# A change to a kernel

A Trainium2 kernel in raw Bass. Each change is traced through the code before it is run; then its result is given, and at the end why.

## The inputs

From the reference program:

~~~python
kernel_name = 'mk_conv_preact_d2_conv_nchw256_r4_49d22c'
~~~

The reference program's inputs, by name, type and shape:

~~~text
x: float32 [8, 64, 16, 16]
L0_conv_w_off: float32 [27, 64, 3, 3]
L0_conv_b_off: float32 [27]
L0_conv_w_conv: float32 [64, 576]
L1_conv_W: float32 [64, 64]
L1_conv_b: float32 [64]
~~~

## The kernel

This version passes the check below.

~~~python
from contextlib import ExitStack
import numpy as np
import concourse.bass as bass
from concourse import mybir
F32 = mybir.dt.float32
ALU = mybir.AluOpType
ACT = mybir.ActivationFunctionType
AX = mybir.AxisListType
B, C, H, W = 8, 64, 16, 16
N = H * W
TAPS = 9
PAIRS = B // 2
HALF = N // 2
TILES = 4
LOW = 5
PADR, PADC = H + 4, W + 2
GROUP = 4
RING = 3
REACH = 2
EPS_GN = 1e-5
EPS_NORM2 = 1e-8 ** 2
OFFC = 32
def constants():
    p = np.arange(128)
    ident = np.eye(128)
    average = (p[:, None] // 2 == p[None, :] // 2) * 0.5
    ones = (p[:, None] // C == p[None, :] // C) * 1.0
    row = p[:, None] // W
    cy = np.concatenate([8 * j + row - np.arange(H) for j in range(2)], 1)
    cy_window = row % 4 + REACH - np.arange(8)
    cx = (p[:, None] % W) - np.arange(W)
    power = np.full((128, PAIRS), -0.5)
    return np.concatenate([ident, average, power, ones, cy, cy_window, cx], 1).astype(np.float32)
def run_pairs(nc, general, far, y_sb, stored, x, w_off, b_off, w_conv, w1, b1, consts, out):
    BLOCKS = 2 if general else 1
    ROWS = 8 * BLOCKS
    BLOCK_ROWS = [2, 10] if general else [0, 4, 8, 12]
    SLOTS = TILES * TAPS * BLOCKS
    GROUPS = SLOTS // GROUP
    S_BUFS = 1 if general else 2
    POOL_TILE = 2
    DVE_GROUPS = (1, 4, 7, 10, 13, 16) if general else (7,)
    way = "general_" if general else ""
    ctx = ExitStack()
    with ctx:
        def sb(name, shape):
            return ctx.enter_context(nc.sbuf_tensor(way + name, shape, F32))
        def sem(name):
            return ctx.enter_context(nc.semaphore(way + name))
        x_sb = sb("x_sb", [128, PAIRS, N])
        x1_sb = sb("x1_sb", [128, PAIRS, N])
        table = sb("table", [128, consts.shape[1]])
        woff_nat = sb("woff_nat", [27, 2, C * TAPS])
        wconv_nat = sb("wconv_nat", [C, LOW, 2, C])
        w1_nat = sb("w1_nat", [C, 2, C])
        boff_col = sb("boff_col", [128, 1])
        b1_col = sb("b1_col", [128, 1])
        woff_T = sb("woff_T", [128, TAPS, 2 * OFFC])
        wconv_T = sb("wconv_T", [128, LOW, C])
        w1_T = sb("w1_T", [128, 128])
        gpad = sb("gpad", [128, 2, PADR, PADC])
        grows = sb("grows", [128, 2, PADR, W])
        conv_sb = sb("conv_sb", [128, 128])
        hats = sb("hats", [128, 2, 2, 2 * TAPS * (ROWS + W)])
        mask = sb("mask", [128, 2, TILES, TAPS])
        S = sb("S", [128, S_BUFS, TILES * TAPS, BLOCKS * 128])
        ST = sb("ST", [128, 2, TILES * TAPS, BLOCKS, 128])
        xT = sb("xT", [128, 2, len(BLOCK_ROWS), 128])
        sampled = sb("sampled", [128, 2, 2, LOW, N])
        g2 = sb("g2", [128, 2, N])
        g2_sq = sb("g2_sq", [128, N])
        inv_norm2 = sb("inv_norm2", [128, N])
        norm2 = sb("norm2", [128, N])
        inv_pixel = sb("inv_pixel", [128, 4])
        b1_rows = sb("b1_rows", [128, 2, C])
        t_scaled = sb("t_scaled", [128, N])
        tT = sb("tT", [128, 2, 128])
        sim = sb("sim", [128, 2, 2, N])
        sim2 = sb("sim2", [128, 2, 2, N])
        stats6 = sb("stats6", [128, 2, PAIRS, 6])
        mv = sb("mv", [128, 2, PAIRS, 2])
        gmv = sb("gmv", [128, 2, PAIRS, 2])
        gdiff = sb("gdiff", [128, 2, PAIRS])
        var = sb("var", [128, 2, PAIRS])
        rstd = sb("rstd", [128, 2, PAIRS])
        shift = sb("shift", [128, 2, PAIRS])
        warm = sb("warm", [128, 1])
        warm_w = ctx.enter_context(nc.sbuf_tensor(way + "warm_w", [128, N], mybir.dt.bfloat16))
        reach = sb("reach", [128, PAIRS + 2])
        ident = table[:, 0:128]
        average = table[:, 128:256]
        minus_half = table[:, 256:256 + PAIRS]
        early = 256 + PAIRS
        ones_block = table[:, early:early + 128]
        late = table[:, early + 128:]
        cy = late[:, 0:32].rearrange("p (j r) -> p j r", j=2)
        cy_window = late[:, 32:40]
        cx = late[:, 40:40 + W]
        ring = [ctx.enter_context(nc.psum_tensor(way + f"ring{i}", [128, 512], F32)) for i in range(RING)]
        samp_ps = ctx.enter_context(nc.psum_tensor(way + "samp_ps", [128, 2, 512], F32))
        out_ps = ctx.enter_context(nc.psum_tensor(way + "out_ps", [128, 512], F32))
        prep_ps = ctx.enter_context(nc.psum_tensor(way + "prep_ps", [128, 512], F32))
        att_ps = ctx.enter_context(nc.psum_tensor(way + "att_ps", [128, 512], F32))
        x_in = [sem(f"x_in{k}") for k in range(PAIRS)]
        table_in, table_rest_in, woff_in, wrest_in, bias_in, b1_in = sem("table_in"), sem("table_rest_in"), sem("woff_in"), sem("wrest_in"), sem("bias_in"), sem("b1_in")
        zeroed, warm_zeroed = sem("zeroed"), sem("warm_zeroed")
        w_turned, woff_ready, wrest_ready = sem("w_turned"), sem("woff_ready"), sem("wrest_ready")
        gn_own = [sem("gn1_own"), sem("gn2_own")]
        gn_mv = [sem("gn1_mv"), sem("gn2_mv")]
        gn_group = [sem("gn1_group"), sem("gn2_group")]
        gn_var = [sem("gn1_var"), sem("gn2_var")]
        gn_rstd = [sem("gn1_rstd"), sem("gn2_rstd")]
        gn_shift = [sem("gn1_shift"), sem("gn2_shift")]
        g_ready = [sem("g1_ready"), sem("g2_ready")]
        rows_ready, conv_done, conv_out, off_turned = sem("rows_ready"), sem("conv_done"), sem("conv_out"), sem("off_turned")
        dist_ready, mask_ready, abs_ready, hats_ready, hy_masked = (
            sem("dist_ready"), sem("mask_ready"), sem("abs_ready"), sem("hats_ready"), sem("hy_masked"))
        xT_done, xT_out = sem("xT_done"), sem("xT_out")
        S_dve, S_pool = sem("S_dve"), sem("S_pool")
        ring_full, ring_act, ring_dve = sem("ring_full"), sem("ring_act"), sem("ring_dve")
        samp_done, samp_out = sem("samp_done"), sem("samp_out")
        out_done, x1_ready = sem("out_done"), sem("x1_ready")
        sq_ready, norm_t_done, norm2_ready, inv_ready, t_ready = (
            sem("sq_ready"), sem("norm_t_done"), sem("norm2_ready"), sem("inv_ready"), sem("t_ready"))
        tT_done, tT_out = sem("tT_done"), sem("tT_out")
        sim2_ready, sim2_last, att_done, y_own, y_ready = (
            sem("sim2_ready"), sem("sim2_last"), sem("att_done"), sem("y_own"), sem("y_ready"))
        inv_spread, inv_kept, b1_rows_in = sem("inv_spread"), sem("inv_kept"), sem("b1_rows_in")
        reach_own, reach_ready, reach_turned, far_set = sem("reach_own"), sem("reach_ready"), sem("reach_turned"), sem("far_set")
        GN1_FIRST, GN1_REST = (0, 0, 0, 1), (0, 1, 1, PAIRS)
        def gn2(k):
            return (1, k, k, k + 1)
        def group_ps(part):
            ps, n = (prep_ps if part == GN1_FIRST else att_ps), part[3] - part[2]
            return ps[:, 0:2 * n].rearrange("p (k s) -> p k s", s=2)
        items = []
        def tile_of_group(g):
            return (GROUP * g + GROUP - 1) // (TAPS * BLOCKS)
        def last_group(tile):
            return ((tile + 1) * TAPS * BLOCKS - 1) // GROUP
        for k in range(PAIRS + 1):
            for tile in range(TILES):
                if k < PAIRS:
                    items += [("turn", k, g) for g in range(GROUPS) if tile_of_group(g) == tile]
                if tile == 3 and k >= 1:
                    items += [("sim", k - 1, n) for n in range(4 if k == PAIRS else 2)]
        index = {item: i for i, item in enumerate(items)}
        by_dve = [item[0] == "turn" and item[2] in DVE_GROUPS for item in items]
        def emptied_by(engine_is_dve, i):
            return sum(1 for j in range(i + 1) if by_dve[j] == engine_is_dve)
        def wait_emptied(eng, i):
            eng.wait_ge(ring_dve if by_dve[i] else ring_act, emptied_by(by_dve[i], i))
        def wait_emptied_up_to(eng, i):
            for is_dve, s in ((False, ring_act), (True, ring_dve)):
                if emptied_by(is_dve, i):
                    eng.wait_ge(s, emptied_by(is_dve, i))
        def S_count(k, tile, on_pool):
            return sum(1 for n in range(TILES * k + tile + 1) if (n % TILES == POOL_TILE) == on_pool)
        def hats_of(k, j):
            h = hats[:, k % 2, j, :]
            return (h[:, 0:2 * TAPS * ROWS].rearrange("p (s r) -> p s r", r=ROWS),
                    h[:, 2 * TAPS * ROWS:].rearrange("p (s c) -> p s c", c=W))
        def halves(k):
            return [(0,), (1,)] if k == 0 else [(0, 1)]
        def hats_count(k, j):
            return j + 1 if k == 0 else k + 2
        def S_part(k, tile):
            hy, hx = hats_of(k, tile // 2)
            s, of_s = slice(TAPS * (tile % 2), TAPS * (tile % 2) + TAPS), slice(TAPS * tile, TAPS * tile + TAPS)
            return (S[:, k % S_BUFS, of_s, :].rearrange("p s (r c) -> p s r c", c=W),
                    hy[:, s, :].unsqueeze(3).to_broadcast([128, TAPS, ROWS, W]),
                    hx[:, s, :].unsqueeze(2).to_broadcast([128, TAPS, ROWS, W]))
        def image(k):
            return gpad[:, k % 2, 2:2 + H, 1:1 + W]
        block = ctx.enter_context(nc.Block())
        @block.sync
        def _(sp):
            if general:
                sp.wait_ge(stored, 16 * PAIRS)
            pair = lambda a, k: a[2 * k:2 * k + 2].rearrange("b c h w -> (b c) (h w)")
            sp.dma_start(x_sb[:, 0, :], pair(x, 0)).then_inc(x_in[0], 16)
            sp.dma_start(woff_nat[:], w_off.rearrange("o c a b -> o (c a b)").unsqueeze(1).to_broadcast([27, 2, C * TAPS])).then_inc(woff_in, 16)
            sp.wait_ge(zeroed, 1)
            for g in range(4):
                sp.dma_start(boff_col[OFFC * g:OFFC * g + 27, :], b_off.rearrange("(a b) -> a b", b=1)).then_inc(bias_in, 16)
            for k in range(1, PAIRS):
                sp.dma_start(x_sb[:, k, :], pair(x, k)).then_inc(x_in[k], 16)
            first = (LOW - 1) * C
            sp.dma_start(wconv_nat[:, :, 1, :], w_conv[:, first:].rearrange("o (t c) -> o t c", c=C)).then_inc(wrest_in, 16)
            sp.dma_start(w1_nat[:], w1.unsqueeze(1).to_broadcast([C, 2, C])).then_inc(wrest_in, 16)
            for h in range(2):
                sp.dma_start(b1_col[C * h:C * h + C, :], b1.rearrange("(a b) -> a b", b=1)).then_inc(b1_in, 16)
            sp.dma_start(b1_rows[:], b1.unsqueeze(0).unsqueeze(0).to_broadcast([128, 2, C])).then_inc(b1_rows_in, 16)
            for k in range(PAIRS):
                sp.wait_ge(y_ready, k + 1)
                sp.dma_start(pair(out, k), y_sb[:, k, :]).then_inc(stored, 16)
            if general:
                sp.wait_ge(stored, 2 * 16 * PAIRS)
        @block.gpsimd
        def _(pool):
            nc.gpsimd.memset(boff_col[:], 0.0).then_inc(zeroed, 1)
            nc.gpsimd.memset(warm[:], 0.0).then_inc(zeroed, 1)
            nc.gpsimd.memset(woff_T[:], 0.0).then_inc(zeroed, 1)
            nc.gpsimd.memset(gpad[:], 0.0).then_inc(zeroed, 1)
            nc.gpsimd.memset(grows[:], 0.0).then_inc(zeroed, 1)
            nc.gpsimd.memset(wconv_T[:, 0, :], 0.0).then_inc(zeroed, 1)
            nc.gpsimd.memset(w1_T[:], 0.0).then_inc(zeroed, 1)
            def power(part):
                i, n, lo, hi = part
                pool.wait_ge(gn_var[i], n + 1)
                if part == GN1_FIRST:
                    pool.wait_ge(table_in, 16)
                nc.gpsimd.tensor_tensor(rstd[:, i, lo:hi], var[:, i, lo:hi], minus_half[:, lo:hi], ALU.pow).then_inc(gn_rstd[i], 1)
            def multiply(k, tile):
                pool.wait_ge(hy_masked, hats_count(k, tile // 2))
                if k >= S_BUFS:
                    pool.wait_ge(ring_full, index["turn", k - S_BUFS, last_group(tile)] + 1)
                o, a, b = S_part(k, tile)
                nc.gpsimd.tensor_tensor(o, a, b, ALU.mult).then_inc(S_pool, 1)
            def mask_rows(k):
                for js in halves(k):
                    pool.wait_ge(hats_ready, hats_count(k, js[-1]))
                    hy = hats[:, k % 2, js[0]:js[-1] + 1, 0:2 * TAPS * ROWS].rearrange("p j (s r) -> p j s r", r=ROWS)
                    m = mask[:, k % 2, 2 * js[0]:2 * js[-1] + 2].rearrange("p (j t) s -> p j (t s)", t=2)
                    nc.gpsimd.tensor_tensor(hy, hy, m.unsqueeze(3).to_broadcast([128, len(js), 2 * TAPS, ROWS]),
                                            ALU.mult).then_inc(hy_masked, 1)
            def square(k):
                for b in range(2):
                    wait_emptied(pool, index["sim", k, b])
                    if k >= 1:
                        pool.wait_ge(att_done, k)
                    nc.gpsimd.tensor_tensor(sim2[:, b], sim[:, b], sim[:, b], ALU.mult).then_inc(sim2_ready, 1)
            power(GN1_FIRST)
            power(GN1_REST)
            mask_rows(0)
            multiply(0, POOL_TILE)
            for k in range(PAIRS + 1):
                if k >= 1:
                    power(gn2(k - 1))
                if k + 1 < PAIRS:
                    mask_rows(k + 1)
                if 1 <= k < PAIRS:
                    square(k - 1)
                if k + 1 < PAIRS:
                    multiply(k + 1, POOL_TILE)
        @block.tensor
        def _(pe):
            def warm_up(n, ps):
                for _ in range(n):
                    pe.matmul(ps, warm_w[:, 0:128], warm_w[:, 0:ps.shape[1]], start=True, stop=True)
            def turn_weights():
                pe.wait_ge(woff_in, 16)
                for t in range(TAPS):
                    warm_up(1, out_ps[:, 0:128])
                    mm = pe.transpose(att_ps[:, OFFC * t:OFFC * t + 27], woff_nat[:, :, t:C * TAPS:TAPS], ident[0:27, 0:27])
                mm.then_inc(w_turned, 1)
            def turn_more_weights():
                pe.wait_ge(wrest_in, 48)
                for t in range(LOW):
                    pe.transpose(samp_ps[:, 0, C * t:C * t + C], wconv_nat[:, t, :, :].rearrange("o h c -> o (h c)"), ident[0:C, 0:C])
                pe.transpose(samp_ps[:, 0, C * LOW:C * LOW + C], w1_nat[:].rearrange("o h c -> o (h c)"), ident[0:C, 0:C]).then_inc(w_turned, 1)
            def group_means(part):
                i, n, lo, hi = part
                pe.wait_ge(gn_mv[i], hi - lo if i == 0 and n == 0 else hi)
                if part == GN1_REST:
                    pe.wait_ge(woff_ready, 2)
                if part == gn2(0):
                    pe.wait_ge(gn_var[0], 2)
                if i == 1 and n >= 1:
                    pe.wait_ge(y_own, n)
                pe.matmul(group_ps(part), average, mv[:, i, lo:hi, :], start=True, stop=True).then_inc(gn_group[i], 1)
            def convolve(k):
                pe.wait_ge(g_ready[0], k + 1)
                if k == 0:
                    pe.wait_ge(woff_ready, 2)
                if k >= 1:
                    pe.wait_ge(xT_out, k)
                for t in range(TAPS):
                    for j in range(2):
                        r, c = 8 * j + 1 + t // 3, t % 3
                        mm = pe.matmul(prep_ps[64 * j:64 * j + 64, 0:HALF], woff_T[:, t, :],
                                       gpad[:, k % 2, r:r + 8, c:c + W], start=(t == 0), stop=(t == TAPS - 1))
                mm.then_inc(conv_done, 1)
            def turn_offsets(k):
                pe.wait_ge(conv_out, k + 1)
                pe.transpose(prep_ps[:, 128:256], conv_sb[:], ident).then_inc(off_turned, 1)
            def turn_image(k):
                pe.wait_ge(dist_ready, 4 * (k + 1))
                if not general:
                    pe.wait_ge(reach_own, k + 1)
                pe.wait_ge(rows_ready, k + 1)
                for w, r in enumerate(BLOCK_ROWS):
                    mm = pe.transpose(prep_ps[:, 128 * w:128 * w + 128],
                                      grows[:, k % 2, r:r + 8, :].rearrange("p r c -> p (r c)"), ident)
                mm.then_inc(xT_done, 1)
            def turn(k, tile):
                for g in range(GROUPS):
                    if tile_of_group(g) != tile:
                        continue
                    i = index["turn", k, g]
                    pe.wait_ge(S_pool if tile == POOL_TILE else S_dve, S_count(k, tile, tile == POOL_TILE))
                    if i >= RING:
                        wait_emptied(pe, i - RING)
                    for n in range(GROUP):
                        s, w = divmod(GROUP * g + n, BLOCKS)
                        mm = pe.transpose(ring[i % RING][:, 128 * n:128 * n + 128],
                                          S[:, k % S_BUFS, s, 128 * w:128 * w + 128], ident)
                    mm.then_inc(ring_full, 1)
            def sample(k, tile):
                j, b = divmod(tile, 2)
                wait_emptied_up_to(pe, index["turn", k, last_group(tile)])
                pe.wait_ge(xT_out, k + 1)
                if k == 0 and tile == 0:
                    pe.wait_ge(wrest_ready, 1)
                if TILES * k + tile >= 1:
                    pe.wait_ge(samp_out, TILES * k + tile)
                for a in range(2):
                    for w in range(BLOCKS):
                        for h in range(2):
                            s = TAPS * tile + (LOW - 1) * h
                            mm = pe.matmul(samp_ps[64 * h:64 * h + 64, a, 0:LOW * 64], xT[:, k % 2, w if general else 2 * j + a, C * b:C * b + C],
                                           ST[:, k % 2, s:s + LOW, w, 64 * a:64 * a + 64],
                                           start=(w == 0), stop=(w == BLOCKS - 1))
                mm.then_inc(samp_done, 1)
            def project(k):
                pe.wait_ge(samp_out, TILES * (k + 1))
                if k >= 1:
                    pe.wait_ge(x1_ready, k)
                for t in range(LOW):
                    for b in range(2):
                        mm = pe.matmul(out_ps[64 * b:64 * b + 64, 0:N], wconv_T[:, t, :], sampled[:, k % 2, b, t, :],
                                       start=(t == 0), stop=(t == LOW - 1))
                mm.then_inc(out_done, 1)
            def norms_and_t(k):
                pe.wait_ge(g_ready[1], k + 1)
                pe.matmul(att_ps[:, N:2 * N], w1_T[:], g2[:, k % 2, :], start=True, stop=True)
                pe.wait_ge(sq_ready, k + 1)
                if k == 0:
                    pe.wait_ge(table_rest_in, 16)
                pe.matmul(att_ps[:, 0:N], ones_block, g2_sq[:], start=True, stop=True).then_inc(norm_t_done, 1)
            def norms_and_t_last():
                g, sq = g2[:, (PAIRS - 1) % 2, :], g2_sq[:]
                pe.wait_ge(g_ready[1], PAIRS)
                for m in range(2):
                    pe.matmul(att_ps[:, 128 * m:128 * m + 128], g[:, 128 * m:128 * m + 128], w1_T[:], start=True, stop=True)
                pe.wait_ge(sq_ready, PAIRS)
                for m in range(2):
                    mm = pe.matmul(att_ps[:, N + 128 * m:N + 128 * m + 128], sq[:, 128 * m:128 * m + 128], ones_block, start=True, stop=True)
                mm.then_inc(norm_t_done, 1)
            def spread_inverse():
                pe.wait_ge(inv_ready, PAIRS)
                pe.wait_ge(t_ready, PAIRS)
                for m in range(2):
                    for b in range(2):
                        mm = pe.matmul(att_ps[64 * b:64 * b + 64, 128 * m:128 * m + 128],
                                       inv_pixel[:, 2 * m + b:2 * m + b + 1].to_broadcast([128, 64]), ident, start=True, stop=True)
                mm.then_inc(inv_spread, 1)
            def turn_t(k):
                pe.wait_ge(t_ready, k + 1)
                for m in range(2):
                    mm = pe.transpose(att_ps[:, 128 * m:128 * m + 128], t_scaled[:, 128 * m:128 * m + 128], ident)
                mm.then_inc(tT_done, 1)
            def similarities(k):
                for b in range(2):
                    i = index["sim", k, b]
                    wait_emptied(pe, i - RING)
                    for m in range(2):
                        g = g2[64 * b:64 * b + 64, k % 2, :]
                        mm = pe.matmul(ring[i % RING][:, N * m:N * m + N], g[:, 128 * m:128 * m + 128], g,
                                       start=True, stop=True)
                    mm.then_inc(ring_full, 1)
            def similarities_last():
                for n in range(4):
                    b, m = divmod(n, 2)
                    i = index["sim", PAIRS - 1, n]
                    wait_emptied(pe, i - RING)
                    g = g2[64 * b:64 * b + 64, (PAIRS - 1) % 2, :]
                    pe.matmul(ring[i % RING][:, 0:N], g[:, 128 * m:128 * m + 128], g, start=True, stop=True).then_inc(ring_full, 1)
            def attend(k):
                pe.wait_ge(tT_out, k + 1)
                if k < PAIRS - 1:
                    pe.wait_ge(sim2_ready, 2 * k + 2)
                else:
                    pe.wait_ge(inv_kept, 1)
                for m in range(2):
                    if k == PAIRS - 1:
                        pe.wait_ge(sim2_last, 3 + m)
                    for b in range(2):
                        mm = pe.matmul(att_ps[64 * b:64 * b + 64, N:2 * N], tT[:, m, 64 * b:64 * b + 64],
                                       sim2[:, b, m, :], start=(m == 0), stop=(m == 1))
                mm.then_inc(att_done, 1)
            def turn_reach():
                pe.wait_ge(reach_ready, 1)
                pe.wait_ge(xT_out, PAIRS)
                pe.transpose(prep_ps[0:1, 0:128], reach[:, PAIRS:PAIRS + 1], ident).then_inc(reach_turned, 1)
            pe.wait_ge(warm_zeroed, 1)
            warm_up(14, out_ps[:, 0:N])
            pe.wait_ge(table_in, 16)
            group_means(GN1_FIRST)
            turn_weights()
            warm_up(6, out_ps[:, 0:N])
            convolve(0)
            group_means(GN1_REST)
            turn_offsets(0)
            turn_more_weights()
            warm_up(6, out_ps[:, 0:N])
            turn_image(0)
            warm_up(4, out_ps[:, 0:N])
            turn(0, 0)
            for k in range(PAIRS + 1):
                main, after = k < PAIRS, k >= 1
                ahead = k + 1 < PAIRS
                if ahead and k >= 1:
                    convolve(k + 1)
                if main:
                    turn(k, 1)
                if ahead and k == 0:
                    convolve(k + 1)
                if k == PAIRS:
                    warm_up(10, samp_ps[:, 0, 0:N])
                if after:
                    group_means(gn2(k - 1))
                if main:
                    sample(k, 0)
                if k == PAIRS:
                    warm_up(17, samp_ps[:, 0, 0:N])
                if main:
                    turn(k, 2)
                if ahead:
                    turn_offsets(k + 1)
                if main:
                    sample(k, 1)
                    turn(k, 3)
                if k == PAIRS:
                    norms_and_t_last()
                elif after:
                    norms_and_t(k - 1)
                if main:
                    sample(k, 2)
                if ahead:
                    turn_image(k + 1)
                if k == PAIRS - 1 and not general:
                    turn_reach()
                if k == PAIRS:
                    similarities_last()
                    spread_inverse()
                    warm_up(4, samp_ps[:, 0, 0:N])
                elif after:
                    similarities(k - 1)
                    turn_t(k - 1)
                if main:
                    sample(k, 3)
                if ahead:
                    turn(k + 1, 0)
                if after:
                    attend(k - 1)
                if main:
                    project(k)
        @block.scalar
        def _(act):
            act.dma_start(table[:, 0:early], consts[:, 0:early]).then_inc(table_in, 16)
            act.dma_start(table[:, early:], consts[:, early:]).then_inc(table_rest_in, 16)
            act.wait_ge(zeroed, 2)
            nc.scalar.activation(warm[:], warm[:], ACT.Sigmoid)
            act.dma_start(wconv_nat[:, :, 0, :], w_conv[:, 0:LOW * C].rearrange("o (t c) -> o t c", c=C)).then_inc(wrest_in, 16)
            act.wait_ge(w_turned, 1)
            act.wait_ge(zeroed, 3)
            turned = att_ps[64:128, 0:TAPS * OFFC].rearrange("p (t o) -> p t o", o=OFFC)[:, :, 0:27]
            nc.scalar.copy(woff_T[64:128, :, OFFC:OFFC + 27], turned).then_inc(woff_ready, 1)
            def normalised_rows(k):
                act.wait_ge(gn_shift[0], 1 if k == 0 else 2)
                if k == 0:
                    act.wait_ge(zeroed, 5)
                if k >= 2:
                    act.wait_ge(xT_done, k - 1)
                nc.scalar.activation(grows[:, k % 2, 2:2 + H, :].rearrange("p r c -> p (r c)"), x_sb[:, k, :], ACT.Identity,
                                     bias=shift[:, 0, k:k + 1], scale=rstd[:, 0, k:k + 1]).then_inc(rows_ready, 1)
            def conv_bias(k):
                act.wait_ge(conv_done, k + 1)
                if k == 0:
                    act.wait_ge(bias_in, 64)
                if k >= 1:
                    act.wait_ge(off_turned, k)
                nc.scalar.activation(conv_sb[:], prep_ps[:, 0:HALF], ACT.Identity, bias=boff_col[:, 0:1]).then_inc(conv_out, 1)
            def weights_out():
                act.wait_ge(w_turned, 2)
                act.wait_ge(zeroed, 7)
                nc.scalar.copy(wconv_T[:, 1:LOW, :], samp_ps[:, 0, C:C * LOW].rearrange("p (t o) -> p t o", o=C))
                nc.scalar.copy(wconv_T[0:64, 0, :], samp_ps[0:64, 0, 0:C])
                nc.scalar.copy(w1_T[0:64, 0:64], samp_ps[0:64, 0, C * LOW:C * LOW + C])
                nc.scalar.copy(w1_T[64:128, 64:128], samp_ps[64:128, 0, C * LOW:C * LOW + C]).then_inc(wrest_ready, 1)
            def make_mask(k):
                act.wait_ge(off_turned, k + 1)
                offs = prep_ps[:, 128:256].rearrange("p (t o) -> p t o", o=OFFC)
                nc.scalar.activation(mask[:, k % 2], offs[:, :, 2 * TAPS:3 * TAPS], ACT.Sigmoid).then_inc(mask_ready, 1)
            def image_out(k):
                act.wait_ge(xT_done, k + 1)
                if k >= 2:
                    act.wait_ge(samp_done, TILES * (k - 1))
                n = len(BLOCK_ROWS) * 128
                nc.scalar.copy(xT[:, k % 2].rearrange("p w c -> p (w c)"), prep_ps[:, 0:n]).then_inc(xT_out, 1)
            def groups_out(k, tile):
                for g in range(GROUPS):
                    if tile_of_group(g) != tile or g in DVE_GROUPS:
                        continue
                    i = index["turn", k, g]
                    act.wait_ge(ring_full, i + 1)
                    if k >= 2:
                        act.wait_ge(samp_done, TILES * (k - 1))
                    dst = ST[:, k % 2].rearrange("p s w q -> p (s w q)")[:, 512 * g:512 * g + 512]
                    nc.scalar.copy(dst, ring[i % RING][:]).then_inc(ring_act, 1)
            def sampled_out(k, tile):
                j, b = divmod(tile, 2)
                act.wait_ge(samp_done, TILES * k + tile + 1)
                if k >= 2:
                    act.wait_ge(out_done, k - 1)
                dst = sampled[:, k % 2, b, :, HALF * j:HALF * j + HALF].rearrange("p t (a q) -> p a t q", a=2)
                src = samp_ps[:, :, 0:LOW * 64].rearrange("p a (t q) -> p a t q", t=LOW)
                nc.scalar.copy(dst, src).then_inc(samp_out, 1)
            def squares(k):
                act.wait_ge(g_ready[1], k + 1)
                if k >= 1:
                    act.wait_ge(norm_t_done, k)
                nc.scalar.activation(g2_sq[:], g2[:, k % 2, :], ACT.Square).then_inc(sq_ready, 1)
            def t_out(k):
                act.wait_ge(tT_done, k + 1)
                if k >= 1:
                    act.wait_ge(att_done, k)
                nc.scalar.copy(tT[:].rearrange("p m c -> p (m c)"), att_ps[:, 0:N]).then_inc(tT_out, 1)
            def relu_similarities(k):
                for b in range(2):
                    i = index["sim", k, b]
                    act.wait_ge(ring_full, i + 1)
                    if k >= 1:
                        act.wait_ge(sim2_ready, 2 * k)
                    nc.scalar.activation(sim[:, b].rearrange("p m n -> p (m n)"), ring[i % RING][:], ACT.Relu).then_inc(ring_act, 1)
            def relu_similarities_last():
                act.wait_ge(sim2_ready, 2 * (PAIRS - 1))
                for n in range(4):
                    i = index["sim", PAIRS - 1, n]
                    act.wait_ge(ring_full, i + 1)
                    nc.scalar.activation(sim[:, n // 2, n % 2], ring[i % RING][:, 0:N], ACT.Relu).then_inc(ring_act, 1)
            def inverse_out():
                act.wait_ge(inv_spread, 1)
                act.wait_ge(y_own, PAIRS - 1)
                nc.scalar.copy(inv_norm2[:], att_ps[:, 0:N]).then_inc(inv_kept, 1)
            normalised_rows(0)
            conv_bias(0)
            make_mask(0)
            weights_out()
            image_out(0)
            groups_out(0, 0)
            normalised_rows(1)
            for k in range(PAIRS + 1):
                main, after = k < PAIRS, k >= 1
                ahead = k + 1 < PAIRS
                if ahead and k >= 1:
                    conv_bias(k + 1)
                if main:
                    groups_out(k, 1)
                if ahead and k == 0:
                    conv_bias(k + 1)
                if main:
                    sampled_out(k, 0)
                    groups_out(k, 2)
                if ahead:
                    make_mask(k + 1)
                if after:
                    squares(k - 1)
                if main:
                    sampled_out(k, 1)
                if main:
                    groups_out(k, 3)
                    sampled_out(k, 2)
                if ahead:
                    image_out(k + 1)
                if k == PAIRS:
                    relu_similarities_last()
                    inverse_out()
                elif after:
                    relu_similarities(k - 1)
                    t_out(k - 1)
                if k + 2 < PAIRS:
                    normalised_rows(k + 2)
                if main:
                    sampled_out(k, 3)
                if ahead:
                    groups_out(k + 1, 0)
        @block.vector
        def _(dve):
            nc.vector.memset(warm_w[:], 0.0).then_inc(warm_zeroed, 1)
            own = [0, 0]
            def statistics(i, k):
                if i == 0:
                    dve.wait_ge(x_in[k], 16)
                else:
                    dve.wait_ge(x1_ready, k + 1)
                src = (x_sb if i == 0 else x1_sb)[:, k, :]
                nc.vector.bn_stats(stats6[:, i, k, :], src).then_inc(gn_own[i], 1)
                own[i] += 1
                dve.wait_ge(gn_own[i], own[i])
                nc.vector.bn_aggr(mv[:, i, k, :], stats6[:, i, k, :]).then_inc(gn_mv[i], 1)
            def group_variance(part):
                i, n, lo, hi = part
                dve.wait_ge(gn_group[i], n + 1)
                nc.vector.tensor_copy(gmv[:, i, lo:hi, :], group_ps(part)).then_inc(gn_own[i], 1)
                nc.vector.tensor_tensor(gdiff[:, i, lo:hi], group_ps(part)[:, :, 0], mv[:, i, lo:hi, 0],
                                        ALU.subtract).then_inc(gn_own[i], 1)
                dve.wait_ge(gn_own[i], own[i] + 2)
                nc.vector.tensor_tensor(var[:, i, lo:hi], gdiff[:, i, lo:hi], gdiff[:, i, lo:hi], ALU.mult).then_inc(gn_own[i], 1)
                own[i] += 3
                dve.wait_ge(gn_own[i], own[i])
                nc.vector.scalar_tensor_tensor(out=var[:, i, lo:hi], in0=gmv[:, i, lo:hi, 1], scalar=EPS_GN,
                                               in1=var[:, i, lo:hi], op0=ALU.add, op1=ALU.add).then_inc(gn_var[i], 1)
            def scale_and_shift(part):
                i, n, lo, hi = part
                dve.wait_ge(gn_rstd[i], n + 1)
                nc.vector.scalar_tensor_tensor(out=shift[:, i, lo:hi], in0=gmv[:, i, lo:hi, 0], scalar=-1.0,
                                               in1=rstd[:, i, lo:hi], op0=ALU.mult, op1=ALU.mult).then_inc(gn_shift[i], 1)
                dve.wait_ge(gn_shift[i], n + 1)
            def normalise(i, k):
                if i == 0:
                    src, dst = x_sb[:, k, :].rearrange("p (h w) -> p h w", w=W), image(k)
                    if k == 0:
                        dve.wait_ge(zeroed, 4)
                    if k >= 2:
                        dve.wait_ge(xT_done, k - 1)
                else:
                    src, dst = x1_sb[:, k, :], g2[:, k % 2, :]
                nc.vector.tensor_scalar(dst, src, rstd[:, i, k:k + 1], shift[:, i, k:k + 1], ALU.mult, ALU.add).then_inc(g_ready[i], 1)
            def distances(k, j):
                if j == 0:
                    dve.wait_ge(mask_ready, k + 1)
                if k == 0 and j == 0:
                    dve.wait_ge(table_rest_in, 16)
                if k >= 2:
                    dve.wait_ge(S_pool, S_count(k - 2, TILES - 1, True))
                    dve.wait_ge(S_dve, S_count(k - 2, TILES - 1, False))
                offs = prep_ps[:, 128:256].rearrange("p (t o) -> p t o", o=OFFC)
                ty, tx = (h.rearrange("p (t s) r -> p t s r", s=TAPS) for h in hats_of(k, j))
                rows = cy[:, j, :] if general else cy_window
                for n, (t, of, size) in enumerate(((ty, rows, ROWS), (tx, cx, W))):
                    nc.vector.tensor_tensor(t, offs[:, 2 * j:2 * j + 2, TAPS * n:TAPS * n + TAPS].unsqueeze(3).to_broadcast([128, 2, TAPS, size]),
                                            of.unsqueeze(1).unsqueeze(1).to_broadcast([128, 2, TAPS, size]),
                                            ALU.add).then_inc(dist_ready, 1)
                if j == 1 and not general:
                    nc.vector.tensor_reduce(reach[:, k:k + 1], offs[:, :, 0:TAPS], AX.XY, ALU.max,
                                            apply_absolute_value=True).then_inc(reach_own, 1)
            def make_hats(k, js):
                dve.wait_ge(dist_ready, 4 * k + 2 * js[-1] + 2)
                h = hats[:, k % 2, js[0]:js[-1] + 1, :]
                bits = h.bitcast(mybir.dt.int32)
                nc.vector.tensor_scalar(bits, bits, 0x7FFFFFFF, None, ALU.bitwise_and).then_inc(abs_ready, 1)
                dve.wait_ge(abs_ready, hats_count(k, js[-1]))
                nc.vector.tensor_scalar(h, h, 1.0, -1.0, ALU.min, ALU.add).then_inc(hats_ready, 1)
            def farthest():
                dve.wait_ge(reach_own, PAIRS)
                nc.vector.tensor_reduce(reach[:, PAIRS:PAIRS + 1], reach[:, 0:PAIRS], AX.X, ALU.max).then_inc(reach_ready, 1)
            def set_far():
                dve.wait_ge(reach_turned, 1)
                nc.vector.tensor_reduce(reach[0:1, PAIRS + 1:PAIRS + 2], prep_ps[0:1, 0:128], AX.X, ALU.max).then_inc(reach_own, 1)
                dve.wait_ge(reach_own, PAIRS + 1)
                nc.vector.tensor_scalar(far, reach[0:1, PAIRS + 1:PAIRS + 2], float(REACH), None, ALU.is_gt).then_inc(far_set, 1)
            def multiply(k, tile):
                dve.wait_ge(hy_masked, hats_count(k, tile // 2))
                if k >= S_BUFS:
                    dve.wait_ge(ring_full, index["turn", k - S_BUFS, last_group(tile)] + 1)
                o, a, b = S_part(k, tile)
                nc.vector.tensor_tensor(o, a, b, ALU.mult).then_inc(S_dve, 1)
            def groups_out(k, tile):
                for g in range(GROUPS):
                    if tile_of_group(g) != tile or g not in DVE_GROUPS:
                        continue
                    i = index["turn", k, g]
                    dve.wait_ge(ring_full, i + 1)
                    if k >= 2:
                        dve.wait_ge(samp_done, TILES * (k - 1))
                    dst = ST[:, k % 2].rearrange("p s w q -> p (s w q)")[:, 512 * g:512 * g + 512]
                    nc.vector.tensor_copy(dst, ring[i % RING][:]).then_inc(ring_dve, 1)
            def residual(k):
                dve.wait_ge(out_done, k + 1)
                nc.vector.tensor_tensor(x1_sb[:, k, :], out_ps[:, 0:N], x_sb[:, k, :], ALU.add).then_inc(x1_ready, 1)
            def square_last():
                dve.wait_ge(att_done, PAIRS - 1)
                for n in range(4):
                    b, m = divmod(n, 2)
                    wait_emptied(dve, index["sim", PAIRS - 1, n])
                    nc.vector.tensor_tensor(sim2[:, b, m], sim[:, b, m], sim[:, b, m], ALU.mult).then_inc(sim2_last, 1)
            def scale_t_last():
                dve.wait_ge(norm_t_done, PAIRS)
                dve.wait_ge(b1_rows_in, 16)
                dve.wait_ge(tT_done, PAIRS - 1)
                dve.wait_ge(att_done, PAIRS - 1)
                norms = att_ps[:, N:2 * N].rearrange("p (s c) -> p s c", c=C)[:, :, 0]
                nc.vector.tensor_scalar(norm2[:, 0:4], norms, EPS_NORM2, None, ALU.max).then_inc(norm2_ready, 1)
                nc.vector.tensor_tensor(t_scaled[:].rearrange("p (m c) -> p m c", m=2), att_ps[:, 0:N].rearrange("p (m c) -> p m c", m=2),
                                        b1_rows[:].rearrange("p b c -> p (b c)").unsqueeze(1).to_broadcast([128, 2, 128]),
                                        ALU.add).then_inc(t_ready, 1)
                dve.wait_ge(norm2_ready, PAIRS)
                nc.vector.reciprocal(inv_pixel[:], norm2[:, 0:4]).then_inc(inv_ready, 1)
                dve.wait_ge(inv_ready, PAIRS)
                dve.wait_ge(t_ready, PAIRS)
                nc.vector.tensor_tensor(tT[:].rearrange("p m (b c) -> p (m b) c", b=2), t_scaled[:].rearrange("p (s c) -> p s c", c=C),
                                        inv_pixel[:].unsqueeze(2).to_broadcast([128, 4, C]), ALU.mult).then_inc(tT_out, 1)
            def scale_t(k):
                dve.wait_ge(norm_t_done, k + 1)
                if k >= 1:
                    dve.wait_ge(y_own, k)
                nc.vector.tensor_scalar(norm2[:], att_ps[:, 0:N], EPS_NORM2, None, ALU.max).then_inc(norm2_ready, 1)
                dve.wait_ge(norm2_ready, k + 1)
                nc.vector.reciprocal(inv_norm2[:], norm2[:]).then_inc(inv_ready, 1)
                dve.wait_ge(inv_ready, k + 1)
                if k == 0:
                    dve.wait_ge(b1_in, 32)
                if k >= 1:
                    dve.wait_ge(tT_done, k)
                nc.vector.scalar_tensor_tensor(out=t_scaled[:], in0=att_ps[:, N:2 * N], scalar=b1_col[:, 0:1],
                                               in1=inv_norm2[:], op0=ALU.add, op1=ALU.mult).then_inc(t_ready, 1)
            def finish(k):
                dve.wait_ge(att_done, k + 1)
                if k == PAIRS - 1:
                    dve.wait_ge(inv_kept, 1)
                y = y_sb[:, k, :]
                nc.vector.tensor_tensor(y, att_ps[:, N:2 * N], inv_norm2[:], ALU.mult).then_inc(y_own, 1)
                dve.wait_ge(y_own, k + 1)
                nc.vector.tensor_tensor(y, y, x1_sb[:, k, :], ALU.add).then_inc(y_ready, 1)
            statistics(0, 0)
            group_variance(GN1_FIRST)
            scale_and_shift(GN1_FIRST)
            normalise(0, 0)
            dve.wait_ge(w_turned, 1)
            dve.wait_ge(zeroed, 7)
            turned = att_ps[0:64, 0:TAPS * OFFC].rearrange("p (t o) -> p t o", o=OFFC)[:, :, 0:27]
            nc.vector.tensor_copy(woff_T[0:64, :, 0:27], turned).then_inc(woff_ready, 1)
            for k in range(1, PAIRS):
                statistics(0, k)
            group_variance(GN1_REST)
            distances(0, 0)
            make_hats(0, (0,))
            distances(0, 1)
            multiply(0, 0)
            make_hats(0, (1,))
            multiply(0, 1)
            scale_and_shift(GN1_REST)
            normalise(0, 1)
            groups_out(0, 0)
            for k in range(PAIRS + 1):
                main, after = k < PAIRS, k >= 1
                ahead = k + 1 < PAIRS
                if k == PAIRS - 1 and not general:
                    farthest()
                if after:
                    statistics(1, k - 1)
                if main:
                    groups_out(k, 1)
                    multiply(k, 3)
                if after:
                    group_variance(gn2(k - 1))
                    scale_and_shift(gn2(k - 1))
                    normalise(1, k - 1)
                if main:
                    groups_out(k, 2)
                if ahead:
                    distances(k + 1, 0)
                    distances(k + 1, 1)
                    make_hats(k + 1, (0, 1))
                if main:
                    groups_out(k, 3)
                if k == PAIRS:
                    scale_t_last()
                elif after:
                    scale_t(k - 1)
                if ahead:
                    multiply(k + 1, 0)
                if k + 2 < PAIRS:
                    normalise(0, k + 2)
                if k == PAIRS - 1 and not general:
                    set_far()
                if k == PAIRS:
                    square_last()
                if after:
                    finish(k - 1)
                if ahead:
                    groups_out(k + 1, 0)
                    multiply(k + 1, 1)
                if main:
                    residual(k)
            if not general:
                dve.wait_ge(far_set, 1)
def build(nc, *args):
    with (nc.sbuf_tensor("far", [1, 1], mybir.dt.int32) as far, nc.sbuf_tensor("y_sb", [128, PAIRS, N], F32) as y_sb,
          nc.semaphore("stored") as stored):
        run_pairs(nc, False, far[:], y_sb, stored, *args)
        too_far = nc.values_load(far[:], min_val=0, max_val=1)
        with nc.If(too_far > 0):
            run_pairs(nc, True, None, y_sb, stored, *args)
        nc.sync.wait_ge(stored, 16 * PAIRS)
def kernel(x, L0_conv_w_off, L0_conv_b_off, L0_conv_w_conv, L1_conv_W, L1_conv_b):
    import concourse.bacc as bacc
    from concourse.bass_utils import run_bass_kernel_spmd
    nc = bacc.Bacc("TRN2", target_bir_lowering=False, num_devices=1)
    given = {"x": x, "w_off": L0_conv_w_off, "b_off": L0_conv_b_off, "w_conv": L0_conv_w_conv,
             "w1": L1_conv_W, "b1": L1_conv_b, "consts": constants()}
    arrays = {name: np.ascontiguousarray(a) for name, a in given.items()}
    args = [nc.dram_tensor(name, a.shape, mybir.dt.from_np(a.dtype), kind="ExternalInput").ap()
            for name, a in arrays.items()]
    out = nc.dram_tensor("out", (B, C, H, W), F32, kind="ExternalOutput").ap()
    build(nc, *args, out)
    result = run_bass_kernel_spmd(nc, [arrays], core_ids=[0])
    return result.results[0]["out"]
~~~

## The check

Each version is built for the chip and then run in the instruction-level simulator with its race detector on. The run must end, and the outputs must be finite and agree with the reference within bounds. A version can fail by a data race, a semaphore race, a deadlock, NaN or inf, wrong values, a read of memory that it has not written, or a refusal by the build. The simulator fills memory that was never written with NaN and refuses most reads of bytes that still belong to an earlier tile.

## Change 1, to the kernel above

~~~diff
--- before.py
+++ after.py
@@ -38,7 +38,7 @@
     SLOTS = TILES * TAPS * BLOCKS
     GROUPS = SLOTS // GROUP
     S_BUFS = 1 if general else 2
-    POOL_TILE = 2
+    POOL_TILE = [1] + [2] * (PAIRS - 1)
     DVE_GROUPS = (1, 4, 7, 10, 13, 16) if general else (7,)
     way = "general_" if general else ""
     ctx = ExitStack()
@@ -134,8 +134,10 @@
             ps, n = (prep_ps if part == GN1_FIRST else att_ps), part[3] - part[2]
             return ps[:, 0:2 * n].rearrange("p (k s) -> p k s", s=2)
         items = []
+        def tile_of_block(n):
+            return n // (TAPS * BLOCKS)
         def tile_of_group(g):
-            return (GROUP * g + GROUP - 1) // (TAPS * BLOCKS)
+            return tile_of_block(GROUP * g)
         def last_group(tile):
             return ((tile + 1) * TAPS * BLOCKS - 1) // GROUP
         for k in range(PAIRS + 1):
@@ -155,13 +157,14 @@
                 if emptied_by(is_dve, i):
                     eng.wait_ge(s, emptied_by(is_dve, i))
         def S_count(k, tile, on_pool):
-            return sum(1 for n in range(TILES * k + tile + 1) if (n % TILES == POOL_TILE) == on_pool)
+            return sum(1 for n in range(TILES * k + tile + 1) if (n % TILES == POOL_TILE[n // TILES]) == on_pool)
+        def wait_S(eng, k, tile):
+            on_pool = tile == POOL_TILE[k]
+            eng.wait_ge(S_pool if on_pool else S_dve, S_count(k, tile, on_pool))
         def hats_of(k, j):
             h = hats[:, k % 2, j, :]
             return (h[:, 0:2 * TAPS * ROWS].rearrange("p (s r) -> p s r", r=ROWS),
                     h[:, 2 * TAPS * ROWS:].rearrange("p (s c) -> p s c", c=W))
-        def halves(k):
-            return [(0,), (1,)] if k == 0 else [(0, 1)]
         def hats_count(k, j):
             return j + 1 if k == 0 else k + 2
         def S_part(k, tile):
@@ -217,13 +220,12 @@
                     pool.wait_ge(ring_full, index["turn", k - S_BUFS, last_group(tile)] + 1)
                 o, a, b = S_part(k, tile)
                 nc.gpsimd.tensor_tensor(o, a, b, ALU.mult).then_inc(S_pool, 1)
-            def mask_rows(k):
-                for js in halves(k):
-                    pool.wait_ge(hats_ready, hats_count(k, js[-1]))
-                    hy = hats[:, k % 2, js[0]:js[-1] + 1, 0:2 * TAPS * ROWS].rearrange("p j (s r) -> p j s r", r=ROWS)
-                    m = mask[:, k % 2, 2 * js[0]:2 * js[-1] + 2].rearrange("p (j t) s -> p j (t s)", t=2)
-                    nc.gpsimd.tensor_tensor(hy, hy, m.unsqueeze(3).to_broadcast([128, len(js), 2 * TAPS, ROWS]),
-                                            ALU.mult).then_inc(hy_masked, 1)
+            def mask_rows(k, js):
+                pool.wait_ge(hats_ready, hats_count(k, js[-1]))
+                hy = hats[:, k % 2, js[0]:js[-1] + 1, 0:2 * TAPS * ROWS].rearrange("p j (s r) -> p j s r", r=ROWS)
+                m = mask[:, k % 2, 2 * js[0]:2 * js[-1] + 2].rearrange("p (j t) s -> p j (t s)", t=2)
+                nc.gpsimd.tensor_tensor(hy, hy, m.unsqueeze(3).to_broadcast([128, len(js), 2 * TAPS, ROWS]),
+                                        ALU.mult).then_inc(hy_masked, 1)
             def square(k):
                 for b in range(2):
                     wait_emptied(pool, index["sim", k, b])
@@ -232,17 +234,18 @@
                     nc.gpsimd.tensor_tensor(sim2[:, b], sim[:, b], sim[:, b], ALU.mult).then_inc(sim2_ready, 1)
             power(GN1_FIRST)
             power(GN1_REST)
-            mask_rows(0)
-            multiply(0, POOL_TILE)
+            mask_rows(0, (0,))
+            multiply(0, POOL_TILE[0])
+            mask_rows(0, (1,))
             for k in range(PAIRS + 1):
                 if k >= 1:
                     power(gn2(k - 1))
                 if k + 1 < PAIRS:
-                    mask_rows(k + 1)
+                    mask_rows(k + 1, (0, 1))
                 if 1 <= k < PAIRS:
                     square(k - 1)
                 if k + 1 < PAIRS:
-                    multiply(k + 1, POOL_TILE)
+                    multiply(k + 1, POOL_TILE[k + 1])
         @block.tensor
         def _(pe):
             def warm_up(n, ps):
@@ -298,7 +301,8 @@
                     if tile_of_group(g) != tile:
                         continue
                     i = index["turn", k, g]
-                    pe.wait_ge(S_pool if tile == POOL_TILE else S_dve, S_count(k, tile, tile == POOL_TILE))
+                    for of in sorted({tile, tile_of_block(GROUP * g + GROUP - 1)}):
+                        wait_S(pe, k, of)
                     if i >= RING:
                         wait_emptied(pe, i - RING)
                     for n in range(GROUP):
@@ -740,9 +744,9 @@
             distances(0, 1)
             multiply(0, 0)
             make_hats(0, (1,))
-            multiply(0, 1)
             scale_and_shift(GN1_REST)
             normalise(0, 1)
+            multiply(0, 2)
             groups_out(0, 0)
             for k in range(PAIRS + 1):
                 main, after = k < PAIRS, k >= 1
@@ -781,8 +785,8 @@
                 if after:
                     finish(k - 1)
                 if ahead:
+                    multiply(k + 1, 1)
                     groups_out(k + 1, 0)
-                    multiply(k + 1, 1)
                 if main:
                     residual(k)
             if not general:
~~~

### Trace

1. Hunks, in order.
- `POOL_TILE` becomes the list `[1, 2, 2, 2]`: on Pool, tile 1 for k=0 and tile 2 for later k.
- `tile_of_group(g)` becomes `GROUP * g // (TAPS * BLOCKS)`, the tile of a group's first block. It feeds `items`, `index`, `turn` and both `groups_out`, so it touches the ring PSUM banks and `ring_full`, `ring_act`, `ring_dve`.
- `S_count` indexes the list; `wait_S` is new; `halves` is removed.
- `mask_rows(k, js)` issues one instruction per call on `hats`, `hy_masked`.
- The Pool prologue becomes mask j=0, multiply(0,1), mask j=1.
- `turn` waits for the tiles of a group's first and last blocks.
- The DVE prologue drops `multiply(0, 1)` and adds `multiply(0, 2)` after `normalise(0, 1)`.
- The DVE loop puts `multiply(k + 1, 1)` before `groups_out(k + 1, 0)`.

2. Group map, first pass (BLOCKS=1, GROUPS=9). The old map gave tile 0: g0,g1; tile 1: g2,g3; tile 2: g4,g5; tile 3: g6,g7,g8. The new map, 4g//9, gives tile 0: g0,g1,g2; tile 1: g3,g4; tile 2: g5,g6; tile 3: g7,g8. `last_group` gives 2,4,6,8, so each tile's own turn now ends at its last group. Group 2 holds slots 8..11, meaning tile 0's last slot and three slots of tile 1. Group 4 (16..19) straddles tiles 1 and 2, and group 6 (24..27) straddles 2 and 3. Every g still belongs to exactly one tile, so `items` remains in ascending g for each k, and PE issues in that same order.

3. Are the counts right when tiles are produced out of numeric order? For k=0 DVE makes tiles 0,2,3, and `S_count(0,0,False)`=1, `S_count(0,2,False)`=2, `S_count(0,3,False)`=3. Pool makes tile 1, and `S_count(0,1,True)`=1. For k=1 DVE makes 0,1,3 with counts 4,5,6, and Pool tile 2 has count 2. Each semaphore has one incrementing engine, and these totals match its issue order. The largest list index is n//4 = 3. This closes.

4. Prologue on Pool. `mask_rows(0, (0,))` waits `hats_ready` ≥ 1 and makes `hy_masked` 1. `multiply(0, 1)` waits `hats_count(0, 0)` = 1, reads the j=0 hats and writes S slots 9..17. `mask_rows(0, (1,))` waits `hats_ready` ≥ 2, from `make_hats(0, (1,))`, and writes only j=1. The mask multiply to tile multiply dependency is covered by `pool.wait_ge(hy_masked, ...)`. In `multiply(0, 2)`, DVE waits `hy_masked` ≥ 2; Pool reaches that increment after `power(GN1_REST)` and its own multiply, neither of which waits on anything DVE issues after `multiply(0, 2)`. No cycle here.

5. First trip of PE. `turn(0, 0)` waits S_dve ≥ 1 for g0,g1, and also S_pool ≥ 1 for g2. `turn(0, 1)` reaches g4 and waits S_dve ≥ 2, from `multiply(0, 2)`. `turn(0, 2)` reaches g6 and waits S_dve ≥ 3, from `multiply(0, 3)`, which DVE issues after `statistics` is skipped and `groups_out(0, 1)` is empty (7 is the only DVE group and lies in tile 3). At the end of trip 0, `turn(1, 0)` needs tile 0 (S_dve ≥ 4) and, for g2, tile 1 (S_dve ≥ 5). DVE has `multiply(1, 0)`, `normalise(0, 2)` (needs `xT_done` ≥ 1, already given), no `finish` since k=0, then `multiply(1, 1)`. Trip 0 closes.

6. Can S be overwritten early? In trip 1, `multiply(2, 0)` waits `ring_full` ≥ index["turn",0,2]+1 = 3, which covers slots 0..8 of buffer 0. Tile 1 would wait for g4, covering 9..17; tile 2 for g6; tile 3 for g8. The straddling groups are included in `last_group`. For `ST`, both engines keep the `samp_done` wait for k ≥ 2, and `sample` waits through `last_group(tile)`. No unordered pair appears.

7. Trip 1, early part. PE runs `convolve(2)`, `turn(1, 1)` (g4 needs S_pool ≥ 2, from Pool's `multiply(1, 2)` in its trip 0), `group_means(gn2(0))`, `sample(1, 0)`, `turn(1, 2)` (g6 needs S_dve ≥ 6, from `multiply(1, 3)`). DVE gets to `multiply(1, 3)` after `statistics(1, 0)`, fed by `residual(0)` and `project(0)`, both in trip 0. These run.

8. Trip 1, tail on PE, as written:
`if ahead: turn(k + 1, 0)`
`if after: attend(k - 1)`
`if main: project(k)`.
So PE issues `turn(2, 0)` and then `attend(0)`. In `turn(2, 0)` the waits for g2 come from `for of in sorted({tile, tile_of_block(GROUP * g + GROUP - 1)})`, which is {0, 1} because block 11//9 = 1. POOL_TILE[2] = 2, so tile 1 is a DVE tile. `S_count(2, 1, False)` is 3 + 3 + 2 = 8, so PE waits S_dve ≥ 8.

9. Who supplies the eighth increment? DVE's multiplies are three for k=0, three for k=1, `multiply(2, 0)` as the seventh and `multiply(2, 1)` as the eighth. The tail of DVE's trip 1 reads `if after: finish(k - 1)` and then `multiply(k + 1, 1)`. `finish(0)` opens with `dve.wait_ge(att_done, k + 1)`, that is att_done ≥ 1. The only increment of `att_done` is the last matmul of `attend`, and `attend(0)` lies behind PE's stalled wait for S_dve ≥ 8.

10. Does another path break the circle? `multiply(2, 1)` is issued once, on DVE, and no other engine increments `S_dve`. The hoist in the last hunk moves `multiply(k + 1, 1)` only above `groups_out(k + 1, 0)`, not above `finish(k - 1)`. Under the old map, `turn(2, 0)` held g0 and g1, slots 0..7, all of tile 0, so it asked only for `multiply(2, 0)` before `attend(0)`. With g2 moved into tile 0, the circle is PE g2 → DVE `multiply(2, 1)` → DVE `finish(0)` → PE `attend(0)` → PE g2. A wait held in an engine's program order blocks what follows, so nothing frees it.

11. General pass, briefly: 4g//18 puts g4 (blocks 16..19) in tile 0, again needing tile 1 before `attend`. The same circle exists there, but the first pass stops before it is reached.

12. Weighing: names, shapes and indices are consistent, the counters match, and the S and hats reuse is guarded. The only fault found is the circular wait in trip k=1, present on every schedule because it rests on two fixed program orders and no input value. It should be met after pair 0's and most of pair 1's work, as PE waiting on `S_dve` and DVE on `att_done`. The forecast is a deadlock.

Verdict before the run: it deadlocks (chance of passing: 2 in 100).

### Result

The version deadlocked.

~~~text
DeadlockException: Deadlock detected!
simulate(): machine quiescent with 9 timeline(s) still parked — deadlock:
  Core 0: DVE waits for PE, PE waits for DVE.
  The program has branches, so an instruction said to be still to come may never run.
  Core 0: DVE is stuck at I-1199 (TensorTensor, kernel.py:728): att_done (Sem159) is 0 and must be >= 1. PE I-509 (Matmult, kernel.py:393) would add 1, but comes 9 instructions after I-499, where PE is stuck; 3 more instructions would add to it.
  Core 0: PE is stuck at I-499 (EventSemaphore, just before kernel.py:310): S_dve (Sem141) is 7 and must be >= 8. DVE I-1204 (TensorTensor, kernel.py:673) would add 1, but comes 3 instructions after I-1199, where DVE is stuck; 4 more instructions would add to it.
  Core 0: PL is stuck at I-111 (TensorTensor, kernel.py:216): gn2_var (Sem123) is 1 and must be >= 2. DVE I-1220 (TensorScalarPtr, kernel.py:617) would add 1, but comes 12 instructions after I-1199, where DVE is stuck; 2 more instructions would add to it.
  Core 0: ACT is stuck at I-955 (EventSemaphore, just before kernel.py:515): ring_full (Sem143) is 22 and must be >= 23. PE I-503 (Matmult, kernel.py:310) would add 1, but comes 4 instructions after I-499, where PE is stuck; 23 more instructions would add to it.
  Core 0: SP is stuck at I-68 (DMACopy, kernel.py:199): y_ready (Sem161) is 0 and must be >= 1. DVE I-120
~~~

## Trying a fix

Steps 8 to 10 found it: S_dve 7 of 8 is `turn(2, 0)`; att_done 0 of 1 is `finish(0)`. `multiply(k + 1, 1)` must precede `finish(k - 1)`; so must `groups_out(k + 1, 0)`, since the general pass's g4 awaits DVE-emptied g1. The message's last line is cut.

~~~diff
--- before.py
+++ after.py
@@ -783,9 +783,9 @@
                 if k == PAIRS:
                     square_last()
-                if after:
-                    finish(k - 1)
                 if ahead:
                     multiply(k + 1, 1)
                     groups_out(k + 1, 0)
+                if after:
+                    finish(k - 1)
                 if main:
                     residual(k)
~~~

`multiply(k + 1, 1)` needs only hats already masked for `multiply(k + 1, 0)` and S slots turned earlier, so PE can finish `turn(k + 1, 0)` and reach `attend(k - 1)`. The groups that `groups_out(k + 1, 0)` awaits are all turned before `attend`. `finish` keeps its waits, and later writers of `att_ps` still wait for `y_own`. No count changes. The remaining risk is a fault hidden behind the deadlock. Chance of passing: 90 in 100.

The patched version passed the check.

The pass confirms that the first pass's circle can be broken in DVE's order. It does not show that the general pass ran, and in the first pass DVE's `groups_out(k + 1, 0)` issues nothing, since its only group, 7, lies in tile 3. So moving `groups_out(k + 1, 0)` is argued from the code and not tested, and the patched version was not run on a chip. The patch cures the fault and keeps the whole change. It gives up an early `finish(k - 1)`. PE's order offers another place, which was not run: `attend(k - 1)` above `turn(k + 1, 0)`.

## Why change 1 failed

The deciding rule shows in the message: an engine stops at its semaphore wait, so an increment behind that wait cannot release it. Before the change, `tile_of_group` used a group's last block, so the early turn of tile 0 never needed tile 1. A chip would hang too: the Trainium skill's page on debugging hangs names an unsatisfiable set of semaphore waits as a cause.

The trace in hindsight. The forecast was right. Steps 8 to 10 decided it, and the message bears them out. Step 12 is wrong to place the stall after pair 0's work: `attend(0)` and `finish(0)` are still to come there, and the message gives `y_ready` as 0. Step 11's circle in the general pass follows from the same program orders, but the failing run stopped before it. Step 11 leaves out a second one there: g4 also waits for DVE to empty g1's bank, behind the same `finish`. By its program order the patched version has neither, since the moved lines serve both passes.

To carry over. When a remapping of groups makes a consumer wait for one more producer before it issues a later increment, check that the added producer, and any engine that must empty a buffer for the added group, does not stand, directly or through another engine, behind a wait on that very increment, in a steady-state trip as well as in the first.
